# A change to a kernel

A Trainium2 kernel in raw Bass for eight cores. Each change is traced through the code before it is run; then its result is given, and at the end why.

## The inputs

From the reference program:

~~~python
kernel_name = 'mk_seq_postln_d1_jaxref_1024_720e92'
def setup_inputs(seed: int = 0):
    np.random.seed(seed)
    _w = jnp.asarray
    def _L0_attn_setup():
        import jax, jax.numpy as jnp
        import numpy as np
        EPS_LAM = 1e-08
        LN_EPS = 1e-05
        def _linear_recurrence(lam, values):
            B, T, D = values.shape
            a = jnp.broadcast_to(lam[None, None, :], (B, T, D))
            def combine(e1, e2):
                a1, b1 = e1
                a2, b2 = e2
                return (a1 * a2, a2 * b1 + b2)
            _, h = jax.lax.associative_scan(combine, (a, values), axis=1)
            return h
        key = jax.random.key(seed)
        ks = jax.random.split(key, 8)
        B, T, D = (8, 8192, 1024)
        x = jax.random.normal(ks[0], (B, T, D), dtype=jnp.float32)
        log_lambda_raw = jax.random.normal(ks[1], (D,), dtype=jnp.float32) * 0.5 - 1.0
        Wb = jax.random.normal(ks[2], (D, D), dtype=jnp.float32) / np.sqrt(D)
        bb = jnp.zeros((D,), dtype=jnp.float32)
        Wc = jax.random.normal(ks[3], (D, D), dtype=jnp.float32) / np.sqrt(D)
        bc = jnp.zeros((D,), dtype=jnp.float32)
        gamma = jnp.ones((D,), dtype=jnp.float32)
        beta = jnp.zeros((D,), dtype=jnp.float32)
        return {'x': x, 'log_lambda_raw': log_lambda_raw, 'Wb': Wb, 'bb': bb, 'Wc': Wc, 'bc': bc, 'gamma': gamma, 'beta': beta}
    _L0_attn_in = _L0_attn_setup()
    def _L0_ffn_setup():
        import jax, jax.numpy as jnp
        import numpy as np
        INT8_MAX = 127.0
        def _absmax_scale(x, axes):
            amax = jnp.max(jnp.abs(x), axis=axes, keepdims=True)
            return jnp.maximum(amax, 1e-12) / INT8_MAX
        key = jax.random.key(seed)
        k1, k2 = jax.random.split(key)
        lhs = jax.random.normal(k1, (4, 8192, 1024), dtype=jnp.float32)
        rhs = jax.random.normal(k2, (1024, 1024), dtype=jnp.float32)
        return {'lhs': lhs, 'rhs': rhs}
    _L0_ffn_in = _L0_ffn_setup()
    _d = {
        "L0_attn_x": _L0_attn_in["x"],
        "L0_attn_log_lambda_raw": _L0_attn_in["log_lambda_raw"],
        "L0_attn_Wb": _L0_attn_in["Wb"],
        "L0_attn_bb": _L0_attn_in["bb"],
        "L0_attn_Wc": _L0_attn_in["Wc"],
        "L0_attn_bc": _L0_attn_in["bc"],
        "L0_attn_gamma": _L0_attn_in["gamma"],
        "L0_attn_beta": _L0_attn_in["beta"],
        "L0_ffn_rhs": _L0_ffn_in["rhs"],
    }
    _x0 = _d["L0_attn_x"]
    _d["L0_attn_x"] = jax.random.normal(jax.random.fold_in(jax.random.key(seed), 1), (8, 8192, 1024), dtype=_x0.dtype)
    del _x0
    return _d
~~~

## The kernel

This version passes the check below.

~~~python
import contextlib
import numpy as np
import concourse.bass as bass
import concourse.mybir as mybir
from concourse.bass_utils import run_bass_kernel_spmd
F32 = mybir.dt.float32
BF16 = mybir.dt.bfloat16
AF = mybir.ActivationFunctionType
OP = mybir.AluOpType
AX = mybir.AxisListType
C23 = 12582912.0
C52 = 6755399441055744.0
LN_EPS = 1e-5
D = 1024
NDT = D // 128
CT = 256
def build_nc(T=8192):
    NT = T // 128
    NCH = T // CT
    NH = 2 * NCH
    nc = bass.Bass("TRN2", target_bir_lowering=False)
    xd = nc.dram_tensor("x", [T, D], F32, kind="ExternalInput")
    xTd = nc.dram_tensor("xT", [NH, 128, 4 * CT], F32, kind="ExternalInput")
    wbTd = nc.dram_tensor("wbT", [4, 128, NDT * 256], F32, kind="ExternalInput")
    wcTd = nc.dram_tensor("wcT", [D, D], F32, kind="ExternalInput")
    rhsTd = nc.dram_tensor("rhsT", [D, D], F32, kind="ExternalInput")
    lrd = nc.dram_tensor("lraw", [128, NDT], F32, kind="ExternalInput")
    bbd = nc.dram_tensor("bb", [128, NDT], F32, kind="ExternalInput")
    bcd = nc.dram_tensor("bc", [D], F32, kind="ExternalInput")
    gad = nc.dram_tensor("gamma", [D], F32, kind="ExternalInput")
    bed = nc.dram_tensor("beta", [D], F32, kind="ExternalInput")
    yd = nc.dram_tensor("y", [T, D], F32, kind="ExternalOutput")
    with contextlib.ExitStack() as stk:
        E = stk.enter_context
        def sbt(name, shape, dt=F32):
            return E(nc.sbuf_tensor(name, shape, dt))
        def sems(names):
            return [E(nc.semaphore(n)) for n in names.split()]
        wbh = sbt("wbh", [128, NDT * D], BF16)
        wbl = sbt("wbl", [128, NDT * D], BF16)
        wsh = sbt("wsh", [128, 7 * 4 * 512], BF16)
        wsl = sbt("wsl", [128, 7 * 4 * 512], BF16)
        qrs = sbt("qrs", [128, NDT * D], BF16)
        gam = sbt("gam", [128, D])
        bet = sbt("bet", [128, D])
        bcr = sbt("bcr", [128, D])
        csr = sbt("csr", [128, D])
        XT = [sbt(f"XT{i}", [128, 4 * CT]) for i in range(2)]
        xh = sbt("xh", [128, NDT * CT], BF16)
        xl = sbt("xl", [128, NDT * CT], BF16)
        gS = sbt("gS", [128, NDT * CT])
        car = sbt("car", [128, NDT])
        Sb = [sbt(f"Sb{i}", [128, 512]) for i in range(2)]
        ah = sbt("ah", [128, 7 * 512], BF16)
        al = sbt("al", [128, 7 * 512], BF16)
        pool = sbt("pool", [128, 8 * D])
        qb = [sbt(f"qb{i}", [128, D], BF16) for i in range(2)]
        qT = [sbt(f"qT{i}", [128, D], BF16) for i in range(2)]
        junk = sbt("junk", [128, D], BF16)
        idf = sbt("idf", [128, 128])
        small = sbt("small", [128, 64])
        stats = [sbt(f"stats{p}", [128, 32]) for p in range(4)]
        def pl(i, n=1):
            return pool[:, i * D:(i + n) * D]
        X = [pl(0), pl(1)]
        Z = [pl(2), pl(3), pl(4), pl(5)]
        Tb, Aq = pl(6), pl(7)
        def xrow(i):
            return X[i % 2] if i < NT - 2 else XT[i % 2][:]
        ST = [pl(2 * n, 2) for n in range(4)]
        RS = [csr[:], Z[2], Z[3], Tb, Aq, csr[:], Z[2], Z[3]]
        WT = [qrs[:].bitcast(F32)[:, i * 2048:(i + 1) * 2048] for i in range(2)]
        G = gS[:].rearrange("p (k t) -> p k t", k=NDT)
        def gq(tile, half):
            return G[:, half * 4:half * 4 + 4, tile * 128:tile * 128 + 128]
        def blocks(t):
            return t.rearrange("p (k t) -> p k t", k=4)
        def piece(w, r):
            return blocks(w[:, r * 512:(r + 1) * 512])
        PSRC = [gq(0, 0), blocks(Sb[0][:]), gq(0, 1), blocks(Sb[1][:]), gq(0, 1), gq(1, 0), gq(1, 1)]
        WP = [2, 4, 0, 5, 1, 3, 6]
        def wcomb(w, m, k):
            return w[:, (m * 4 + k) * 512:(m * 4 + k + 1) * 512]
        def wcombs(w, m0, m1, k):
            return w[:].rearrange("p (m k f) -> p m k f", m=7, k=4)[:, m0:m1, k, :]
        def col(o, w=1):
            return small[:, o:o + w]
        lamc, omc, bbc, nbb, csc, ics = (col(8 * j, 8) for j in range(6))
        wS, wN, cxc, i127, eps, chi, clo, ncx = (col(48 + j) for j in range(8))
        u12 = col(56, 4)
        SCI = {nm: j for j, nm in enumerate(
            ("szn0", "szn1", "mu1", "be1", "sq1", "va1", "rs1", "sr1", "mu2", "be2", "sq2", "va2", "rs2",
             "nm2", "am", "sro", "ivs", "sr2", "mu3", "be3", "sq3", "va3", "rs3", "nm3"))}
        def sc(i, nm):
            o = SCI[nm]
            return stats[i % 4][:, o:o + 1]
        ps1 = [E(nc.psum_tensor(f"psa{i}", [128, 512], F32)) for i in range(3)]
        ps2 = [E(nc.psum_tensor(f"psb{i}", [128, 512], F32)) for i in range(3)]
        ps3 = [E(nc.psum_tensor(f"psc{i}", [128, 512], F32)) for i in range(2)]
        ld_lam, ld_bb, ld_g, ld_be, ld_bc = sems("ld_lam ld_bb ld_g ld_be ld_bc")
        ld_wb = sems("ld_wb0 ld_wb1 ld_wb2 ld_wb3 ld_wb4")
        ld_wc = sems("ld_wc0 ld_wc1 ld_wc2 ld_wc3")
        ld_r = sems("ld_r0 ld_r1 ld_r2 ld_r3 ld_r4 ld_r5 ld_r6 ld_r7")
        ld_xT = sems("ld_xT0 ld_xT1")
        ld_x = sems("ld_x0 ld_x1")
        st_y = sems("st_y0 st_y1 st_y2 st_y3")
        g_iota, v_id, v_set, a_lam, v_om, a_wh, v_wl = sems("g_iota v_id v_set a_lam v_om a_wh v_wl")
        a_sc, v_T, a_cr, a_cs, v_cr, v_cs2 = sems("a_sc v_T a_cr a_cs v_cr v_cs2")
        v_bb, p_bc, v_bc = sems("v_bb p_bc v_bc")
        v_mx, v_cs, a_rA, v_rc, a_rq, p_cs, a_csr = sems("v_mx v_cs a_rA v_rc a_rq p_cs a_csr")
        ld_rT = sems("ld_rT0 ld_rT1")
        a_xh, g_xl, p_m1, v_scan, v_car, v_S, a_ph, g_pl = sems("a_xh g_xl p_m1 v_scan v_car v_S a_ph g_pl")
        g_xc, g_xb, p_m2, v_z, v_s1, v_t, a_s1, v_r1 = sems("g_xc g_xb p_m2 v_z v_s1 v_t a_s1 v_r1")
        v_s2, a_s2, a_nm2, a_n2, v_am, a_A, v_q = sems("v_s2 a_s2 a_nm2 a_n2 v_am a_A v_q")
        ld_qT = sems("ld_qT0 ld_qT1")
        p_m3, v_t3, v_r2, v_s3, a_s3, a_nm3, a_y = sems("p_m3 v_t3 v_r2 v_s3 a_s3 a_nm3 a_y")
        def quarter(w, n, k0=0, k1=NDT):
            return w[:].rearrange("p (k f) -> p k f", k=NDT)[:, k0:k1, n * 256:(n + 1) * 256]
        def stq(n, k0=0, k1=NDT):
            return ST[n].rearrange("p (k f) -> p k f", k=NDT)[:, k0:k1, :]
        with nc.Block() as blk:
            @blk.sync
            def _(e):
                def load_xT(m):
                    if m >= 2:
                        e.wait_ge(a_xh, m - 1)
                        e.wait_ge(g_xl, m - 1)
                    e.dma_start(XT[m % 2][:], xTd.ap()[m]).then_inc(ld_xT[m % 2], 16)
                def load_x(i):
                    if i >= NT - 2:
                        e.wait_ge(a_xh, i + 1)
                        e.wait_ge(g_xl, i + 1)
                    elif i >= 2:
                        e.wait_ge(v_r1, i - 1)
                    else:
                        wc_gone(0)
                    e.dma_start(xrow(i), bass.AP(xd, i * 128 * D, [[D, 128], [1, D]])).then_inc(ld_x[i % 2], 16)
                def load_wc(n):
                    e.wait_ge(v_wl, n + 1)
                    e.dma_start(ST[n].rearrange("p (k f) -> p k f", k=2),
                                bass.AP(wcTd, n * 128 * D, [[D, 128], [512 * D, 2], [1, D]])).then_inc(ld_wc[n], 16)
                def wc_gone(n):
                    e.wait_ge(a_cr, 2 * n + 2)
                    e.wait_ge(v_T, 4 * n + 4)
                    e.wait_ge(v_cr, 2 * n + 2)
                def load_r(j):
                    if 1 <= j < 5:
                        wc_gone(2 + (j - 1) // 2)
                    elif j >= 5:
                        e.wait_ge(a_rq, j - 4)
                    e.dma_start(RS[j], bass.AP(rhsTd, j * 128 * D, [[D, 128], [1, D]])).then_inc(ld_r[j], 16)
                def turn_r(j):
                    if j == 0:
                        e.wait_ge(a_cs, 4)
                        e.wait_ge(v_cs2, 4)
                    e.wait_ge(a_rq, j + 1)
                    e.dma_start_transpose(qrs[:].rearrange("p (k f) -> p k f", k=NDT)[:, :, j * 128:(j + 1) * 128],
                                          qT[j % 2][:]).then_inc(ld_rT[j % 2], 16)
                def turn_q(i):
                    if i >= 2:
                        e.wait_ge(p_m3, 2 * (i - 2) + 2)
                    else:
                        e.wait_ge(ld_rT[i], 64)
                    e.wait_ge(v_q, i + 1)
                    e.dma_start_transpose(qT[i % 2][:].rearrange("p (k f) -> p k f", k=NDT),
                                          qb[i % 2][:]).then_inc(ld_qT[i % 2], 16)
                def store_y(i):
                    e.wait_ge(a_y, i + 1)
                    e.dma_start(bass.AP(yd, i * 128 * D, [[D, 128], [1, D]]), Z[i % 4]).then_inc(st_y[i % 4], 16)
                load_xT(0)
                e.dma_start(ST[0][:, 0:1024], wbTd.ap()[0, :, 0:1024]).then_inc(ld_wb[0], 16)
                e.dma_start(ST[0][:, 1024:2048], wbTd.ap()[0, :, 1024:2048]).then_inc(ld_wb[4], 16)
                load_xT(1)
                for n in range(1, 4):
                    e.dma_start(ST[n], wbTd.ap()[n]).then_inc(ld_wb[n], 16)
                load_xT(2)
                load_xT(3)
                for n in range(4):
                    load_wc(n)
                load_r(0)
                load_xT(4)
                load_xT(5)
                e.dma_start(bcr[:], bass.AP(bcd, 0, [[0, 128], [1, D]])).then_inc(ld_bc, 16)
                load_x(0)
                e.dma_start(bet[:], bass.AP(bed, 0, [[0, 128], [1, D]])).then_inc(ld_be, 16)
                load_x(1)
                load_r(1)
                load_r(2)
                load_r(3)
                load_r(4)
                e.dma_start(gam[:], bass.AP(gad, 0, [[0, 128], [1, D]])).then_inc(ld_g, 16)
                for j in range(3):
                    turn_r(j)
                    load_r(5 + j)
                turn_r(3)
                turn_r(4)
                for c in range(NCH - 1):
                    if c > 1:
                        store_y(2 * c - 2)
                    load_x(2 * c + 2)
                    if c == 0:
                        turn_r(5)
                    if c + 3 < NCH:
                        load_xT(2 * c + 6)
                    if c == 0:
                        turn_r(6)
                    if c + 3 < NCH:
                        load_xT(2 * c + 7)
                    if c == 0:
                        turn_r(7)
                    if c == 1:
                        store_y(0)
                    turn_q(2 * c)
                    if c:
                        store_y(2 * c - 1)
                    load_x(2 * c + 3)
                    turn_q(2 * c + 1)
                turn_q(NT - 2)
                store_y(NT - 4)
                turn_q(NT - 1)
                for i in range(NT - 3, NT):
                    store_y(i)
                for r in range(4):
                    e.wait_ge(st_y[r], 16 * (NT // 4))
            @blk.gpsimd
            def _(e):
                e.iota(idf[:], [[1, 128]], channel_multiplier=0,
                       allow_small_or_imprecise_dtypes=True).then_inc(g_iota, 1)
                e.iota(junk[:, 0:128], [[0, 128]], channel_multiplier=1,
                       allow_small_or_imprecise_dtypes=True).then_inc(g_iota, 1)
                def x_lo(m):
                    c, h = m // 2, m % 2
                    e.wait_ge(a_xh, m + 1)
                    if c >= 2:
                        e.wait_ge(p_m1, 4 * c)
                    hi, lo = (ah, al) if c == 0 else (xh, xl)
                    e.tensor_tensor(lo[:, h * 1024:(h + 1) * 1024], XT[m % 2][:],
                                    hi[:, h * 1024:(h + 1) * 1024], OP.subtract).then_inc(g_xl, 1)
                def g_lo(c, r):
                    e.wait_ge(a_ph, 7 * c + r + 1)
                    e.tensor_tensor(piece(al, r), PSRC[r], piece(ah, r), OP.subtract).then_inc(g_pl, 1)
                def x_bc(i):
                    e.wait_ge(ld_x[i % 2], 16 * (i // 2 + 1))
                    if i < 2:
                        e.wait_ge(a_cr, 4)
                        e.wait_ge(v_T, 8)
                        e.wait_ge(v_cr, 4)
                        e.wait_ge(v_bc, 2)
                    elif i < 4:
                        e.wait_ge(a_rq, i + 5)
                    if i >= 4:
                        e.wait_ge(st_y[i % 4], 16 * (i // 4))
                    e.tensor_tensor(Z[i % 4], xrow(i), bcr[:], OP.add).then_inc(g_xc, 1)
                def x_beta(i):
                    e.wait_ge(g_xc, i + 1)
                    if i == 0:
                        e.wait_ge(ld_be, 16)
                    e.tensor_tensor(xrow(i), xrow(i), bet[:], OP.add).then_inc(g_xb, 1)
                for m in range(4):
                    x_lo(m)
                for r in range(7):
                    g_lo(0, r)
                x_bc(0)
                x_bc(1)
                x_beta(0)
                x_beta(1)
                for c in range(NCH - 1):
                    for r in range(3):
                        g_lo(c + 1, r)
                    if c + 2 < NCH:
                        x_lo(2 * c + 4)
                    g_lo(c + 1, 3)
                    g_lo(c + 1, 4)
                    if c + 2 < NCH:
                        x_lo(2 * c + 5)
                    g_lo(c + 1, 5)
                    g_lo(c + 1, 6)
                    for i in (2 * c + 2, 2 * c + 3):
                        x_bc(i)
                        x_beta(i)
            @blk.tensor
            def _(e):
                def mm1(c, g):
                    n = 4 * c + g
                    b = n % 3
                    hi, lo = (ah, al) if c == 0 else (xh, xl)
                    if g == 0:
                        e.wait_ge(a_xh, 2 * c + 1)
                    if n >= 3:
                        e.wait_ge(v_scan, 2 * (n - 3) + 2)
                    idx = 0
                    for t, (wt, xt) in enumerate(((wbh, hi), (wbl, hi), (wbh, lo))):
                        if t == 1 and c == 0:
                            e.wait_ge(v_wl, g + 1)
                        if t == 2 and g == 0:
                            e.wait_ge(g_xl, 2 * c + 2)
                        for kk in range(NDT):
                            if t == 0 and kk % 4 == 0 and c == 0:
                                e.wait_ge(a_wh, 1 + kk // 4 if g == 0 else g + 2)
                            if t == 0 and kk == 4 and g == 0:
                                e.wait_ge(a_xh, 2 * c + 2)
                            for jo in range(2):
                                j = 2 * g + jo
                                ins = e.matmul(ps1[b][:, jo * CT:(jo + 1) * CT],
                                               wt[:, kk * D + j * 128: kk * D + (j + 1) * 128],
                                               xt[:, kk * CT:(kk + 1) * CT],
                                               start=(idx == 0), stop=(idx == 47))
                                idx += 1
                    ins.then_inc(p_m1, 1)
                def bias_row(h):
                    idx = 0
                    for u, m, us in (((qT[0], 2, 2), (qT[1], 0, 4)), ((qT[0], 3, 2), (junk, 1, 6)))[h]:
                        e.wait_ge(v_bb, us)
                        for t, (uo, wt) in enumerate(((0, wsh), (512, wsh), (0, wsl))):
                            for kk in range(4):
                                if m == 2 and t == 0:
                                    e.wait_ge(a_cr, 2 * kk + 2)
                                if m == 2 and t == 2:
                                    e.wait_ge(v_cr, 2 * kk + 1)
                                if m == 0 and t == 2:
                                    e.wait_ge(v_cr, 2 * kk + 2)
                                if m == 3 and t == 0:
                                    e.wait_ge(a_cs, kk + 1)
                                if m == 3 and t == 2:
                                    e.wait_ge(v_cs2, kk + 1)
                                ins = e.matmul(ps3[h][:], u[:, uo + kk * 128:uo + (kk + 1) * 128],
                                               wcomb(wt, m, kk), start=(idx == 0), stop=(idx == 23))
                                idx += 1
                    ins.then_inc(p_bc, 1)
                def scale_row():
                    e.wait_ge(v_cs, 16)
                    e.wait_ge(v_bc, 2)
                    e.wait_ge(v_id, 1)
                    for j in range(NDT):
                        ins = e.transpose(ps3[j // 4][:, (j % 4) * 128:(j % 4 + 1) * 128],
                                          csc[:, j:j + 1].broadcast_to([128, 128]), idf[:])
                    ins.then_inc(p_cs, 1)
                def prod(c, r):
                    bank = ps2[(0, 1, 2, 0, 1, 0, 2)[r]]
                    if c or r >= 3:
                        e.wait_ge(v_z, 8 * c + (-1, -3, 0, 1, 2, 4, 3)[r])
                    e.wait_ge(a_ph, 7 * c + r + 1)
                    idx = 0
                    for t, (gt, wt) in enumerate(((ah, wsh), (ah, wsl), (al, wsh))):
                        if t == 2:
                            e.wait_ge(g_pl, 7 * c + r + 1)
                        for kk in range(4):
                            ins = e.matmul(bank[:], gt[:, r * 512 + kk * 128:r * 512 + (kk + 1) * 128],
                                           wcomb(wt, WP[r], kk),
                                           start=(idx == 0 and r in (0, 1, 2, 6)),
                                           stop=(idx == 11), skip_group_check=True)
                            idx += 1
                    ins.then_inc(p_m2, 1)
                def mm3(i, h, ps=ps3):
                    if i == 0:
                        e.wait_ge(a_csr, h + 1)
                        e.wait_ge(ld_rT[0], 64)
                        e.wait_ge(ld_rT[1], 64)
                    elif i == NT - 2:
                        e.wait_ge(v_scan, 8 * NCH)
                    elif i == NT - 1:
                        e.wait_ge(v_t3, 2 * (i - 2) + h + 1)
                    else:
                        e.wait_ge(v_t3, 2 * (i - 1) + h + 1)
                    e.wait_ge(ld_qT[i % 2], 16 * (i // 2 + 1))
                    for kk in range(NDT):
                        ins = e.matmul(ps[h][:], qT[i % 2][:, kk * 128:(kk + 1) * 128],
                                       qrs[:, kk * D + h * 512: kk * D + (h + 1) * 512],
                                       start=(kk == 0), stop=(kk == NDT - 1))
                    ins.then_inc(p_m3, 1)
                for g in range(4):
                    mm1(0, g)
                for g in range(3):
                    mm1(1, g)
                bias_row(0)
                for c in range(NCH - 1):
                    mm1(c + 1, 3)
                    for r in range(3):
                        prod(c, r)
                        if c == 0 and r == 0:
                            bias_row(1)
                    if c == 1:
                        mm3(0, 0)
                        mm3(0, 1)
                    prod(c, 3)
                    prod(c, 4)
                    if c:
                        mm3(2 * c - 1, 0)
                        mm3(2 * c - 1, 1)
                    prod(c, 5)
                    prod(c, 6)
                    if c + 2 < NCH:
                        mm1(c + 2, 0)
                        mm1(c + 2, 1)
                        if c == 0:
                            scale_row()
                        mm1(c + 2, 2)
                        if c:
                            mm3(2 * c, 0)
                            mm3(2 * c, 1)
                for r in range(5):
                    prod(NCH - 1, r)
                mm3(NT - 4, 0)
                mm3(NT - 4, 1)
                prod(NCH - 1, 5)
                prod(NCH - 1, 6)
                mm3(NT - 3, 0)
                mm3(NT - 3, 1)
                mm3(NT - 2, 0, ps1)
                mm3(NT - 2, 1, ps1)
                mm3(NT - 1, 0)
                mm3(NT - 1, 1)
            @blk.vector
            def _(e):
                def w_lo(n):
                    e.wait_ge(a_wh, n + 2)
                    e.tensor_tensor(quarter(wbl, n), stq(n), quarter(wbh, n), OP.subtract).then_inc(v_wl, 1)
                def wc_sums(n):
                    b, t, om = ST[n], WT[n % 2], omc[:, n:n + 1]
                    e.wait_ge(a_sc, n + 1)
                    if n >= 2:
                        e.wait_ge(a_cs, n - 1)
                        e.wait_ge(v_cs2, n - 1)
                    e.scalar_tensor_tensor(t[:, 0:512], b[:, 512:1024], om, b[:, 1536:2048],
                                           OP.mult, OP.subtract).then_inc(v_T, 1)
                    e.wait_ge(v_T, 4 * n + 1)
                    e.scalar_tensor_tensor(t[:, 1024:1536], b[:, 0:512], om, t[:, 0:512],
                                           OP.mult, OP.subtract).then_inc(v_T, 1)
                    e.wait_ge(v_T, 4 * n + 2)
                    e.tensor_tensor(t[:, 512:1024], b[:, 1536:2048], t[:, 1024:1536], OP.subtract).then_inc(v_T, 1)
                    e.tensor_tensor(t[:, 1536:2048], b[:, 1024:1536], t[:, 1024:1536], OP.subtract).then_inc(v_T, 1)
                def wc_lo_raw(n):
                    e.wait_ge(a_cr, 2 * n + 2)
                    e.scalar_tensor_tensor(wcomb(wsl, 2, n), ST[n][:, 0:512], omc[:, n:n + 1], wcomb(wsh, 2, n),
                                           OP.mult, OP.subtract).then_inc(v_cr, 1)
                    e.tensor_tensor(wcombs(wsl, 0, 2, n), ST[n][:, D:2 * D].rearrange("p (m f) -> p m f", m=2),
                                    wcombs(wsh, 0, 2, n), OP.subtract).then_inc(v_cr, 1)
                def wc_lo_sum(n):
                    e.wait_ge(a_cs, n + 1)
                    e.wait_ge(v_T, 4 * n + 4)
                    e.tensor_tensor(wcombs(wsl, 3, 7, n), WT[n % 2].rearrange("p (m f) -> p m f", m=4),
                                    wcombs(wsh, 3, 7, n), OP.subtract).then_inc(v_cs2, 1)
                def bc_add(h):
                    e.wait_ge(p_bc, h + 1)
                    if h == 0:
                        e.wait_ge(ld_bc, 16)
                    e.tensor_tensor(bcr[:, h * 512:(h + 1) * 512], ps3[h][:],
                                    bcr[:, h * 512:(h + 1) * 512], OP.add).then_inc(v_bc, 1)
                def rhs_max(j):
                    e.wait_ge(ld_r[j], 16)
                    e.tensor_reduce(csc[:, j:j + 1], RS[j], AX.X, OP.max,
                                    apply_absolute_value=True).then_inc(v_mx, 1)
                    e.wait_ge(v_mx, j + 1)
                    e.tensor_scalar(csc[:, j:j + 1], csc[:, j:j + 1], 1e-12, i127, OP.max, OP.mult).then_inc(v_cs, 1)
                    e.wait_ge(v_cs, 2 * j + 1)
                    e.reciprocal(ics[:, j:j + 1], csc[:, j:j + 1]).then_inc(v_cs, 1)
                def rhs_clip(j):
                    e.wait_ge(a_rA, j + 1)
                    e.tensor_scalar(RS[j], RS[j], chi, clo, OP.min, OP.max).then_inc(v_rc, 1)
                def scan(n):
                    c, g = n // 4, n % 4
                    e.wait_ge(p_m1, n + 1)
                    if c:
                        e.wait_ge(a_ph, 7 * c - 1 + g // 2)
                        e.wait_ge(g_pl, 7 * c - 1 + g // 2)
                        e.wait_ge(v_car, c)
                    for jo in range(2):
                        j = 2 * g + jo
                        e.tensor_tensor_scan(gS[:, j * CT:(j + 1) * CT],
                                             lamc[:, j:j + 1].broadcast_to([128, CT]),
                                             ps1[n % 3][:, jo * CT:(jo + 1) * CT],
                                             car[:, j:j + 1] if c else nbb[:, j:j + 1],
                                             OP.mult, OP.add).then_inc(v_scan, 1)
                def carry(c):
                    e.wait_ge(v_scan, 8 * c + 8)
                    e.tensor_copy(car[:].unsqueeze(2), G[:, :, CT - 1:CT]).then_inc(v_car, 1)
                def sum1(c):
                    e.wait_ge(v_scan, 8 * c + 8)
                    e.tensor_tensor(blocks(Sb[0][:]), gq(1, 0), gq(1, 1), OP.add).then_inc(v_S, 1)
                def sum2(c):
                    e.wait_ge(v_S, 4 * c + 1)
                    e.tensor_tensor(blocks(Sb[1][:]), blocks(Sb[0][:]), gq(0, 0), OP.subtract).then_inc(v_S, 1)
                    e.wait_ge(v_car, c + 1)
                    e.tensor_tensor(gq(1, 0), gq(1, 0), gq(0, 0), OP.subtract).then_inc(v_S, 1)
                def sum4(c):
                    e.wait_ge(v_S, 4 * c + 2)
                    e.wait_ge(a_ph, 7 * c + 3)
                    e.wait_ge(g_pl, 7 * c + 3)
                    e.tensor_tensor(gq(0, 1), gq(0, 1), blocks(Sb[1][:]), OP.subtract).then_inc(v_S, 1)
                def evac(c, n):
                    r, bank, tile, half = ((0, 0, 0, 0), (1, 1, 1, 1), (2, 2, 0, 0), (3, 0, 0, 1), (4, 1, 0, 1),
                                           (5, 0, 1, 0), (5, 0, 1, 1), (6, 2, 1, 0))[n]
                    i = 2 * c + tile
                    e.wait_ge(p_m2, 7 * c + r + 1)
                    zh = Z[i % 4][:, half * 512:(half + 1) * 512]
                    if n in (0, 1, 3, 5):
                        e.wait_ge(g_xc, i + 1)
                        e.tensor_tensor(zh, ps2[bank][:], zh, OP.add).then_inc(v_z, 1)
                    else:
                        e.wait_ge(v_z, 8 * c + (0, 0, 1, 0, 4, 0, 2, 6)[n])
                        e.scalar_tensor_tensor(zh, ps2[bank][:], 1.0, zh, OP.mult, OP.add,
                                               accum_out=sc(i, f"szn{half}")).then_inc(v_z, 1)
                def mean_bias(mu, be, vsem, n):
                    e.wait_ge(vsem, n)
                    e.scalar_tensor_tensor(be, mu, mu, eps, OP.mult, OP.subtract, reverse1=True).then_inc(vsem, 1)
                def norm1_t(i):
                    if i == 0:
                        e.wait_ge(a_rq, 4)
                    e.wait_ge(v_z, 8 * (i // 2) + (8 if i % 2 else 5))
                    e.tensor_scalar(sc(i, "mu1"), sc(i, "szn0"), sc(i, "szn1"), -1.0 / D,
                                    OP.add, OP.mult).then_inc(v_s1, 1)
                    mean_bias(sc(i, "mu1"), sc(i, "be1"), v_s1, 2 * i + 1)
                    if i == 0:
                        e.wait_ge(ld_g, 16)
                    e.scalar_tensor_tensor(Tb, Z[i % 4], sc(i, "mu1"), gam[:], OP.add, OP.mult).then_inc(v_t, 1)
                def norm1_r(i):
                    e.wait_ge(v_t, i + 1)
                    e.wait_ge(a_s1, 3 * i + 3)
                    e.wait_ge(g_xb, i + 1)
                    e.scalar_tensor_tensor(Z[i % 4], Tb, sc(i, "rs1"), xrow(i), OP.mult, OP.add,
                                           accum_out=sc(i, "sr1")).then_inc(v_r1, 1)
                    e.wait_ge(v_r1, i + 1)
                    e.tensor_scalar(sc(i, "mu2"), sc(i, "sr1"), -1.0 / D, None, OP.mult).then_inc(v_s2, 1)
                    mean_bias(sc(i, "mu2"), sc(i, "be2"), v_s2, 2 * i + 1)
                def absmax(i):
                    e.wait_ge(a_n2, i + 1)
                    e.tensor_reduce(sc(i, "am"), Z[i % 4], AX.X, OP.max, apply_absolute_value=True).then_inc(v_am, 1)
                    e.wait_ge(v_am, 3 * i + 1)
                    e.tensor_scalar(sc(i, "sro"), sc(i, "am"), 1e-12, i127, OP.max, OP.mult).then_inc(v_am, 1)
                    e.wait_ge(v_am, 3 * i + 2)
                    e.reciprocal(sc(i, "ivs"), sc(i, "sro")).then_inc(v_am, 1)
                def q_round(i):
                    e.wait_ge(a_A, i + 1)
                    if i >= 2:
                        e.wait_ge(ld_qT[i % 2], 16 * (i // 2))
                    e.tensor_scalar(qb[i % 2][:], Aq, cxc, None, OP.subtract).then_inc(v_q, 1)
                def mm3_evac(i, ps=ps3):
                    for h in range(2):
                        e.wait_ge(p_m3, 2 * i + h + 1)
                        if h == 0:
                            e.wait_ge(v_am, 3 * i + 2)
                            e.wait_ge(a_csr, 2)
                        e.scalar_tensor_tensor(Tb[:, h * 512:(h + 1) * 512], ps[h][:], sc(i, "sro"),
                                               csr[:, h * 512:(h + 1) * 512], OP.mult, OP.mult).then_inc(v_t3, 1)
                    e.wait_ge(v_t3, 2 * i + 2)
                    e.wait_ge(a_A, i + 1)
                    e.scalar_tensor_tensor(Z[i % 4], Tb, 1.0, Z[i % 4], OP.mult, OP.add,
                                           accum_out=sc(i, "sr2")).then_inc(v_r2, 1)
                    e.wait_ge(v_r2, i + 1)
                    e.tensor_scalar(sc(i, "mu3"), sc(i, "sr2"), -1.0 / D, None, OP.mult).then_inc(v_s3, 1)
                    mean_bias(sc(i, "mu3"), sc(i, "be3"), v_s3, 2 * i + 1)
                e.memset(wS, 1.0).then_inc(v_set, 1)
                e.memset(i127, 127.0).then_inc(v_set, 1)
                e.memset(eps, LN_EPS).then_inc(v_set, 1)
                e.wait_ge(v_set, 3)
                e.reciprocal(i127, i127).then_inc(v_set, 1)
                e.tensor_scalar(wS, wS, C52, C52, OP.add, OP.subtract).then_inc(v_set, 1)
                e.wait_ge(v_set, 5)
                e.tensor_scalar(wN, wS, -1.0, 1.0, OP.mult, OP.add).then_inc(v_set, 1)
                e.tensor_scalar(cxc, wS, C52, C23, OP.mult, OP.bypass).then_inc(v_set, 1)
                e.wait_ge(v_set, 7)
                e.scalar_tensor_tensor(cxc, wN, C23, cxc, OP.mult, OP.add).then_inc(v_set, 1)
                e.wait_ge(v_set, 8)
                e.tensor_scalar(chi, cxc, 127.0, None, OP.add).then_inc(v_set, 1)
                e.tensor_scalar(clo, cxc, -127.0, None, OP.add).then_inc(v_set, 1)
                e.tensor_scalar(ncx, cxc, -1.0, None, OP.mult).then_inc(v_set, 1)
                e.wait_ge(g_iota, 2)
                e.tensor_tensor(idf[:], idf[:], junk[:, 0:128], OP.is_equal).then_inc(v_id, 1)
                w_lo(0)
                e.wait_ge(a_lam, 1)
                e.tensor_scalar(omc, lamc, -1.0, 1.0, OP.mult, OP.add).then_inc(v_om, 1)
                w_lo(1)
                e.wait_ge(v_om, 1)
                e.tensor_scalar(ics, omc, 1e-30, None, OP.max).then_inc(v_om, 1)
                e.wait_ge(v_om, 2)
                e.reciprocal(ics, ics).then_inc(v_om, 1)
                e.wait_ge(v_om, 3)
                e.wait_ge(ld_bb, 16)
                e.tensor_tensor(bbc, bbc, ics, OP.mult).then_inc(v_om, 1)
                e.wait_ge(v_om, 4)
                e.tensor_scalar(nbb, bbc, -1.0, None, OP.mult).then_inc(v_om, 1)
                e.wait_ge(v_om, 5)
                e.tensor_tensor(u12, bbc[:, 0:4], bbc[:, 4:8], OP.add).then_inc(v_om, 1)
                w_lo(2)
                e.wait_ge(v_om, 6)
                e.wait_ge(v_id, 1)
                e.wait_ge(v_set, 11)
                scan(0)
                w_lo(3)
                scan(1)
                wc_sums(0)
                scan(2)
                scan(3)
                carry(0)
                sum1(0)
                sum2(0)
                for n, (u, dst) in enumerate(((bbc[:, 0:4], qT[0]), (bbc[:, 4:8], qT[1]), (u12, junk))):
                    ub = u.unsqueeze(2).broadcast_to([128, 4, 128])
                    e.tensor_copy(blocks(dst[:, 0:512]), ub).then_inc(v_bb, 1)
                    e.wait_ge(v_bb, 2 * n + 1)
                    e.tensor_tensor(blocks(dst[:, 512:1024]), ub, blocks(dst[:, 0:512]), OP.subtract).then_inc(v_bb, 1)
                wc_lo_raw(0)
                wc_sums(1)
                sum4(0)
                wc_lo_raw(1)
                wc_lo_sum(0)
                scan(4)
                wc_sums(2)
                wc_lo_raw(2)
                wc_lo_sum(1)
                wc_sums(3)
                wc_lo_raw(3)
                scan(5)
                wc_lo_sum(2)
                wc_lo_sum(3)
                rhs_max(0)
                bc_add(0)
                scan(6)
                bc_add(1)
                rhs_max(1)
                scan(7)
                carry(1)
                sum1(1)
                rhs_clip(0)
                evac(0, 0)
                sum2(1)
                rhs_max(2)
                evac(0, 1)
                rhs_clip(1)
                rhs_max(3)
                evac(0, 2)
                rhs_clip(2)
                rhs_max(4)
                evac(0, 3)
                rhs_clip(3)
                sum4(1)
                evac(0, 4)
                norm1_t(0)
                rhs_clip(4)
                norm1_r(0)
                rhs_max(5)
                evac(0, 5)
                evac(0, 6)
                rhs_max(6)
                rhs_clip(5)
                absmax(0)
                evac(0, 7)
                rhs_max(7)
                rhs_clip(6)
                norm1_t(1)
                rhs_clip(7)
                q_round(0)
                norm1_r(1)
                scan(8)
                absmax(1)
                scan(9)
                q_round(1)
                scan(10)
                for c in range(1, NCH - 1):
                    a, b = 2 * c, 2 * c + 1
                    scan(4 * c + 7)
                    carry(c + 1)
                    sum1(c + 1)
                    evac(c, 0)
                    sum2(c + 1)
                    evac(c, 1)
                    evac(c, 2)
                    if c == 1:
                        mm3_evac(0)
                    evac(c, 3)
                    sum4(c + 1)
                    evac(c, 4)
                    norm1_t(a)
                    norm1_r(a)
                    mm3_evac(a - 1)
                    evac(c, 5)
                    evac(c, 6)
                    absmax(a)
                    evac(c, 7)
                    if c + 2 == NCH:
                        break
                    norm1_t(b)
                    q_round(a)
                    norm1_r(b)
                    scan(4 * c + 8)
                    absmax(b)
                    scan(4 * c + 9)
                    q_round(b)
                    scan(4 * c + 10)
                    mm3_evac(a)
                evac(NCH - 1, 0)
                norm1_t(NT - 3)
                q_round(NT - 4)
                evac(NCH - 1, 1)
                norm1_r(NT - 3)
                evac(NCH - 1, 2)
                evac(NCH - 1, 3)
                absmax(NT - 3)
                evac(NCH - 1, 4)
                norm1_t(NT - 2)
                q_round(NT - 3)
                norm1_r(NT - 2)
                mm3_evac(NT - 4)
                evac(NCH - 1, 5)
                evac(NCH - 1, 6)
                evac(NCH - 1, 7)
                absmax(NT - 2)
                norm1_t(NT - 1)
                q_round(NT - 2)
                norm1_r(NT - 1)
                mm3_evac(NT - 3)
                absmax(NT - 1)
                q_round(NT - 1)
                mm3_evac(NT - 2, ps1)
                mm3_evac(NT - 1)
            @blk.scalar
            def _(e):
                def x_hi(m):
                    c, h = m // 2, m % 2
                    e.wait_ge(ld_xT[m % 2], 16 * (m // 2 + 1))
                    if c >= 2:
                        e.wait_ge(p_m1, 4 * c)
                    hi = ah if c == 0 else xh
                    e.copy(hi[:, h * 1024:(h + 1) * 1024], XT[m % 2][:]).then_inc(a_xh, 1)
                def w_hi(n):
                    if n == 0:
                        for k0 in (0, 4):
                            e.wait_ge(ld_wb[k0], 16)
                            e.copy(quarter(wbh, 0, k0, k0 + 4), stq(0, k0, k0 + 4)).then_inc(a_wh, 1)
                    else:
                        e.wait_ge(ld_wb[n], 16)
                        e.copy(quarter(wbh, n), stq(n)).then_inc(a_wh, 1)
                def wc_scale(n):
                    e.wait_ge(ld_wc[n], 16)
                    if n == 0:
                        e.wait_ge(v_om, 1)
                    e.activation(ST[n][:, D:2 * D], ST[n][:, D:2 * D], AF.Copy,
                                 scale=omc[:, n + 4:n + 5]).then_inc(a_sc, 1)
                def wc_hi_raw(n):
                    e.wait_ge(a_sc, n + 1)
                    e.copy(wcombs(wsh, 0, 2, n), ST[n][:, D:2 * D].rearrange("p (m f) -> p m f", m=2)).then_inc(a_cr, 1)
                    e.activation(wcomb(wsh, 2, n), ST[n][:, 0:512], AF.Copy, scale=omc[:, n:n + 1]).then_inc(a_cr, 1)
                def wc_hi_sum(n):
                    e.wait_ge(v_T, 4 * n + 4)
                    e.copy(wcombs(wsh, 3, 7, n), WT[n % 2].rearrange("p (m f) -> p m f", m=4)).then_inc(a_cs, 1)
                def g_hi(c, r):
                    if c:
                        e.wait_ge(p_m2, 7 * (c - 1) + r + 1)
                    elif r == 0:
                        e.wait_ge(p_m1, 4)
                    if r == 0:
                        e.wait_ge(v_scan, 8 * c + 4)
                    elif r in (2, 6):
                        e.wait_ge(v_scan, 8 * c + 8)
                    else:
                        e.wait_ge(v_S, 4 * c + {1: 1, 3: 2, 5: 3, 4: 4}[r])
                    e.copy(piece(ah, r), PSRC[r]).then_inc(a_ph, 1)
                def rhs_A(j):
                    e.wait_ge(v_cs, 2 * j + 2)
                    e.activation(RS[j], RS[j], AF.Identity, bias=cxc, scale=ics[:, j:j + 1]).then_inc(a_rA, 1)
                def rhs_q(j):
                    e.wait_ge(v_rc, j + 1)
                    if j < 2:
                        e.wait_ge(p_bc, 2)
                    else:
                        e.wait_ge(ld_rT[j % 2], 16 * (j // 2))
                    e.activation(qT[j % 2][:], RS[j], AF.Identity, bias=ncx, scale=1.0).then_inc(a_rq, 1)
                def rstd(i, t, vsem, asem):
                    sq, be, va, rs = (sc(i, x + t) for x in ("sq", "be", "va", "rs"))
                    e.wait_ge(asem, 3 * i + 1)
                    e.wait_ge(vsem, 2 * i + 2)
                    e.activation(va, sq, AF.Ln, bias=be, scale=1.0 / D).then_inc(asem, 1)
                    e.wait_ge(asem, 3 * i + 2)
                    e.activation(rs, va, AF.Exp, bias=0.0, scale=-0.5).then_inc(asem, 1)
                def norm1(i):
                    e.wait_ge(v_z, 8 * (i // 2) + (8 if i % 2 else 5))
                    e.activation(junk[:], Z[i % 4], AF.Square, accum_out=sc(i, "sq1")).then_inc(a_s1, 1)
                    rstd(i, "1", v_s1, a_s1)
                def norm2(i):
                    e.wait_ge(v_r1, i + 1)
                    e.activation(junk[:], Z[i % 4], AF.Square, accum_out=sc(i, "sq2")).then_inc(a_s2, 1)
                    rstd(i, "2", v_s2, a_s2)
                    e.wait_ge(a_s2, 3 * i + 3)
                    e.activation(sc(i, "nm2"), sc(i, "mu2"), AF.Copy, scale=sc(i, "rs2")).then_inc(a_nm2, 1)
                    e.wait_ge(a_nm2, i + 1)
                    e.activation(Z[i % 4], Z[i % 4], AF.Identity, bias=sc(i, "nm2"),
                                 scale=sc(i, "rs2")).then_inc(a_n2, 1)
                def scale_q(i):
                    e.wait_ge(a_n2, i + 1)
                    e.wait_ge(v_am, 3 * i + 3)
                    if i:
                        e.wait_ge(v_q, i)
                    else:
                        e.wait_ge(a_rq, 5)
                    e.activation(Aq, Z[i % 4], AF.Identity, bias=cxc, scale=sc(i, "ivs")).then_inc(a_A, 1)
                def norm3(i):
                    e.wait_ge(v_r2, i + 1)
                    e.activation(junk[:], Z[i % 4], AF.Square, accum_out=sc(i, "sq3")).then_inc(a_s3, 1)
                    rstd(i, "3", v_s3, a_s3)
                    e.wait_ge(a_s3, 3 * i + 3)
                    e.activation(sc(i, "nm3"), sc(i, "mu3"), AF.Copy, scale=sc(i, "rs3")).then_inc(a_nm3, 1)
                    e.wait_ge(a_nm3, i + 1)
                    e.activation(Z[i % 4], Z[i % 4], AF.Identity, bias=sc(i, "nm3"),
                                 scale=sc(i, "rs3")).then_inc(a_y, 1)
                e.dma_start(lamc, lrd.ap()).then_inc(ld_lam, 16)
                e.dma_start(bbc, bbd.ap()).then_inc(ld_bb, 16)
                x_hi(0)
                e.wait_ge(ld_lam, 16)
                e.activation(lamc, lamc, AF.Sigmoid).then_inc(a_lam, 1)
                w_hi(0)
                x_hi(1)
                w_hi(1)
                w_hi(2)
                x_hi(2)
                w_hi(3)
                x_hi(3)
                wc_scale(0)
                wc_hi_raw(0)
                wc_scale(1)
                wc_hi_sum(0)
                wc_hi_raw(1)
                for r in range(4):
                    g_hi(0, r)
                wc_scale(2)
                wc_hi_raw(2)
                wc_hi_sum(1)
                for r in range(4, 7):
                    g_hi(0, r)
                wc_scale(3)
                wc_hi_raw(3)
                wc_hi_sum(2)
                wc_hi_sum(3)
                rhs_A(0)
                rhs_A(1)
                x_hi(4)
                x_hi(5)
                g_hi(1, 0)
                rhs_q(0)
                g_hi(1, 1)
                rhs_A(2)
                rhs_q(1)
                g_hi(1, 2)
                rhs_A(3)
                rhs_q(2)
                g_hi(1, 3)
                rhs_A(4)
                rhs_q(3)
                norm1(0)
                g_hi(1, 4)
                rhs_q(4)
                norm2(0)
                rhs_A(5)
                g_hi(1, 5)
                rhs_A(6)
                rhs_q(5)
                scale_q(0)
                g_hi(1, 6)
                rhs_A(7)
                rhs_q(6)
                norm1(1)
                rhs_q(7)
                norm2(1)
                scale_q(1)
                e.wait_ge(p_cs, 1)
                e.wait_ge(a_rq, 6)
                for h in range(2):
                    e.copy(csr[:, h * 512:(h + 1) * 512], ps3[h][:]).then_inc(a_csr, 1)
                for c in range(1, NCH - 1):
                    a, b = 2 * c, 2 * c + 1
                    if c > 1:
                        norm3(a - 2)
                    if c + 2 < NCH:
                        x_hi(2 * c + 4)
                        x_hi(2 * c + 5)
                    for r in range(4):
                        g_hi(c + 1, r)
                    norm1(a)
                    if c == 1:
                        norm3(0)
                    g_hi(c + 1, 4)
                    norm2(a)
                    g_hi(c + 1, 5)
                    scale_q(a)
                    g_hi(c + 1, 6)
                    norm1(b)
                    norm3(a - 1)
                    norm2(b)
                    scale_q(b)
                norm1(NT - 2)
                norm2(NT - 2)
                norm3(NT - 4)
                scale_q(NT - 2)
                norm1(NT - 1)
                norm2(NT - 1)
                norm3(NT - 3)
                scale_q(NT - 1)
                norm3(NT - 2)
                norm3(NT - 1)
    return nc
def kernel(L0_attn_x, L0_attn_log_lambda_raw, L0_attn_Wb, L0_attn_bb,
           L0_attn_Wc, L0_attn_bc, L0_attn_gamma, L0_attn_beta, L0_ffn_rhs):
    B, T, _ = L0_attn_x.shape
    nc = build_nc(T=T)
    nc.finalize()
    def quarters(w):
        return np.ascontiguousarray(np.asarray(w).T.reshape(NDT, 128, 4, 256).transpose(2, 1, 0, 3)).reshape(4, 128, -1)
    def halves(x):
        x = x.reshape(T // CT, CT, 2, 4, 128).transpose(0, 2, 4, 3, 1)
        return np.ascontiguousarray(x).reshape(T // CT * 2, 128, 4 * CT)
    base = {
        "wbT": quarters(L0_attn_Wb),
        "wcT": np.ascontiguousarray(np.asarray(L0_attn_Wc).T),
        "rhsT": np.ascontiguousarray(np.asarray(L0_ffn_rhs).T),
        "lraw": np.ascontiguousarray(np.asarray(L0_attn_log_lambda_raw).reshape(NDT, 128).T),
        "bb": np.ascontiguousarray(np.asarray(L0_attn_bb).reshape(NDT, 128).T),
        "bc": np.ascontiguousarray(np.asarray(L0_attn_bc)),
        "gamma": np.ascontiguousarray(np.asarray(L0_attn_gamma)),
        "beta": np.ascontiguousarray(np.asarray(L0_attn_beta)),
    }
    x = np.asarray(L0_attn_x)
    in_maps = [dict(base, x=np.ascontiguousarray(x[b]), xT=halves(x[b]))
               for b in range(B)]
    res = run_bass_kernel_spmd(nc, in_maps, core_ids=list(range(B)))
    return np.stack([np.asarray(res.results[b]["y"]) for b in range(B)], axis=0)
~~~

## The check

Each version is built for the chip and then run in the instruction-level simulator with its race detector on. The run must end, and the outputs must be finite and agree with the reference within bounds. A version can fail by a data race, a semaphore race, a deadlock, NaN or inf, wrong values, a read of memory that it has not written, or a refusal by the build. The simulator fills memory that was never written with NaN and refuses most reads of bytes that still belong to an earlier tile.

## Change 1, to the kernel above

~~~diff
--- before.py
+++ after.py
@@ -195,8 +195,6 @@
                 turn_r(3)
                 turn_r(4)
                 for c in range(NCH - 1):
-                    if c > 1:
-                        store_y(2 * c - 2)
                     load_x(2 * c + 2)
                     if c == 0:
                         turn_r(5)
@@ -208,8 +206,8 @@
                         load_xT(2 * c + 7)
                     if c == 0:
                         turn_r(7)
-                    if c == 1:
-                        store_y(0)
+                    if c:
+                        store_y(2 * c - 2)
                     turn_q(2 * c)
                     if c:
                         store_y(2 * c - 1)
@@ -379,9 +377,9 @@
                         prod(c, r)
                         if c == 0 and r == 0:
                             bias_row(1)
-                    if c == 1:
-                        mm3(0, 0)
-                        mm3(0, 1)
+                    if c:
+                        mm3(2 * c - 2, 0)
+                        mm3(2 * c - 2, 1)
                     prod(c, 3)
                     prod(c, 4)
                     if c:
@@ -395,9 +393,6 @@
                         if c == 0:
                             scale_row()
                         mm1(c + 2, 2)
-                        if c:
-                            mm3(2 * c, 0)
-                            mm3(2 * c, 1)
                 for r in range(5):
                     prod(NCH - 1, r)
                 mm3(NT - 4, 0)
@@ -665,8 +660,7 @@
                     sum2(c + 1)
                     evac(c, 1)
                     evac(c, 2)
-                    if c == 1:
-                        mm3_evac(0)
+                    mm3_evac(a - 2)
                     evac(c, 3)
                     sum4(c + 1)
                     evac(c, 4)
@@ -687,7 +681,6 @@
                     scan(4 * c + 9)
                     q_round(b)
                     scan(4 * c + 10)
-                    mm3_evac(a)
                 evac(NCH - 1, 0)
                 norm1_t(NT - 3)
                 q_round(NT - 4)
@@ -867,16 +860,13 @@
                     e.copy(csr[:, h * 512:(h + 1) * 512], ps3[h][:]).then_inc(a_csr, 1)
                 for c in range(1, NCH - 1):
                     a, b = 2 * c, 2 * c + 1
-                    if c > 1:
-                        norm3(a - 2)
                     if c + 2 < NCH:
                         x_hi(2 * c + 4)
                         x_hi(2 * c + 5)
                     for r in range(4):
                         g_hi(c + 1, r)
                     norm1(a)
-                    if c == 1:
-                        norm3(0)
+                    norm3(a - 2)
                     g_hi(c + 1, 4)
                     norm2(a)
                     g_hi(c + 1, 5)
~~~

### Trace

1. Hunks in order, with NT=64, NCH=32 and c running 0..30 (1..30 on vector and scalar).
 - Sync: `store_y(2 * c - 2)` leaves the head of the iteration and now follows the `load_xT` pair for every c≥1. Touches Z, a_y, st_y.
 - Tensor: `mm3(2 * c - 2, ·)` runs between prod(c,2) and prod(c,3) for every c≥1. Touches ps3, qT, p_m3.
 - Tensor: the `mm3(2 * c, ·)` pair after mm1(c+2,2) is removed.
 - Vector: `mm3_evac(a - 2)` follows evac(c,2) in every trip. Touches Tb, Z, stats, v_t3, v_r2, v_s3.
 - Vector: the tail `mm3_evac(a)` is removed.
 - Scalar: `norm3(a - 2)` follows norm1(a) in every trip. Touches Z, junk, a_s3, a_nm3, a_y.

2. Is every tile still covered once, in order? The old mm3 sequence was 0, 1, 2 at c=1, then 3, 4, up to 58 at c=29, then 59. The new one is 0,1 at c=1; 2,3 at c=2; 28,29 at c=15; 58,59 at c=30; then 60..63 after the loop. mm3_evac, norm3 and store_y give the same list. At c=30 the vector `break` comes after both evacuations. Counts agree: p_m3 is 2i+2 after tile i, and a_y is i+1.

3. Can mm3(2c-2) block the tensor queue at its new place? It waits `v_t3, 2 * (i - 1) + h + 1` with i=2c-2, so it needs mm3_evac(2c-3), which vector runs in trip c-1. It also waits `ld_qT[i % 2]`, from turn_q(2c-2) in sync trip c-1. For c=2: v_t3≥3 and 4 come from mm3_evac(1) in trip 1, and turn_q(2) is in sync trip 1. For c=30: mm3(58) needs mm3_evac(57) and turn_q(58), both in trip 29. At c=1, i=0 uses a_csr and ld_rT as before. Satisfied from earlier trips.

4. Does sync trip c-1 reach turn_q(2c-2)? Ahead of it stand load_x(2c), two load_xT calls and store_y(2c-4). load_xT(2c+5) needs x_lo(2c+3), which follows g_lo(c,4), which needs g_hi(c,4). On scalar that follows norm3(2c-4), which needs mm3_evac(2c-4), placed in vector trip c-1 after evac(c-1,2). That evacuation needs mm3(2c-4), which stands in tensor trip c-1 and relies on trip c-2. The a_y wait of store_y(2c-4) is met by that same norm3. No edge points back to turn_q(2c-2) itself.

5. Is there a cycle inside one trip between tensor, vector and scalar? prod(c,0..2) need v_z 8c-1, (none above) 8c-3, and 8c, all from trip c-1. Then mm3(2c-2) runs, then prod(c,3), which needs `v_z` 8c+1 from evac(c,0), ahead of mm3_evac on vector. Vector does evac 0,1,2, mm3_evac(2c-2), then evac(c,3), which waits for prod(c,3). mm3(2c-1) after prod(c,4) needs v_t3 from mm3_evac(2c-2), already passed. Scalar g_hi(c+1,3) needs prod(c,3) and sum2(c+1), which vector runs before evac(c,1). norm1(a) needs v_z 8c+5 from evac(c,4); norm3(2c-2) needs v_r2 from before it. sum4(c+1) needs g_hi(c+1,2), ahead of norm1 on scalar. Acyclic.

6. Does the later store starve Z? `x_bc(2c+2)` waits st_y for tile 2c-2. store_y(2c-2) needs norm3(2c-2) in scalar trip c. Pool has by then issued all g_lo(c+1,·) and both x_lo calls, so the scans 4c+8..4c+10, which need g_pl up to 7c+14, do not wait on x_bc. The first user of x_bc(2c+2) is evac(c+1,0), next trip. At c=30: x_bc(62) needs st_y[2]≥240, stores 2,6,...,58, fifteen of them; store_y(58) stands before turn_q(60). x_bc(63) needs store_y(59) and load_x(63), behind turn_q(60), whose q_round(60) precedes evac(31,1). evac(31,0) needs only x_bc(62). The tail drains.

7. Does any access rely on the removed store wait before load_x(2c+2)? For i<62, `e.wait_ge(v_r1, i - 1)` asks for norm1_r(2c), which itself waited g_xb and so g_xc and ld_x. X is free and its earlier increments have been consumed. For i=62 the waits are a_xh and g_xl at 63, covering both readers of XT[0].
 The ld_x[0] semaphore deserves a question: can load_x(62) count towards x_bc(60)'s wait of 496? Previously a_y≥59 stood in front; norm3(58) there reached back through mm3_evac(58), q_round(59) and scan(126) to g_lo(30,6), but not to x_bc(60). Now turn_q(59) stands in front, with v_q≥60, i.e. q_round(59), after scan(125). Neither chain contains x_bc(60), so the removed wait did not supply that ordering. Both loads leave the same sync queue; the Trainium skill says completion is not FIFO there, so this spot keeps some doubt, with a slightly earlier issue as the only difference.

8. Shared buffers. Tb: before mm3_evac(2c-2) the last reader is norm1_r(2c-1), whose completion vector awaits by `v_r1, i + 1`; afterwards the v_r2 wait closes Tb before norm1_t(2c). Z[(2c-2)%4]: a_A≥2c-1 closes scale_q's read, and evac in trip c uses the other pair of slots. stats: `sro` of tile 2c-2 is rewritten by absmax(2c+2) in trip c+1, after its read; mu3 and be3 are rewritten by mm3_evac(2c+2), which waits a_A from scale_q(2c+2), behind norm3(2c-2) on scalar.

9. PSUM and qT. ps3[h] is rewritten only after v_t3 of the prior tile; no other access shares those banks in the loop, and ps1/ps2 keep their own v_scan and v_z waits. turn_q(2c) waits `p_m3, 2 * (i - 2) + 2` = 4c-2, that is mm3(2c-2) in tensor trip c, so qT is not overwritten under the later matmul.

10. Weighing. The delayed mm3 stage keeps its tile order, every wait points to an earlier trip or an earlier place, and no operand changed. The riskiest new access is the later matmul read of qT beside the next transpose, closed by turn_q's p_m3 wait; the residual doubt is load_x(62) on ld_x[0]. A pass is forecast.

Verdict before the run: it passes the check (chance of passing: 88 in 100).

### Result

The version failed with a semaphore race.

~~~text
SemaphoreRace: SP (I-717) increments semaphore 124:ld_x0 from 496 to 512 and is not ordered after Pool (I-1682)'s wait for it >= 496, which can be met by SP (I-702) (incremented it to 496) and also by this update: on hardware the wait may pass after either.
~~~

## Trying a fix

Semaphore race: `load_x(62)` takes `ld_x0` from 496 to 512; nothing orders it after `x_bc(60)`'s wait for 496 or `load_x(60)`'s increments. Its `a_xh` and `g_xl` waits for 63 stop at `x_lo(62)`, before `x_bc(60)` on Pool. Step 7 clears the removed wait wrongly: `store_y(58)` waited `a_y` 59, hence `norm3(58)`, `mm3_evac(58)`, `mm3(58)` and `turn_q(58)`'s completion, likely accepted as covering `load_x(60)`, issued earlier on that queue. Moving `store_y(2 * c - 2)` below `load_x(2 * c + 2)` removed it; `turn_q(59)` reaches only `mm3(57)`. A repair must order the load after `x_bc(i - 2)`; that add raises `g_xc` to `i - 1`. Waiting in `load_x` keeps the moved store and gives `load_x(63)` the same guard. Earlier loads have `v_r1`.

~~~diff
--- before.py
+++ after.py
@@ -129,4 +129,5 @@
                 def load_x(i):
                     if i >= NT - 2:
+                        e.wait_ge(g_xc, i - 1)
                         e.wait_ge(a_xh, i + 1)
                         e.wait_ge(g_xl, i + 1)
~~~

`g_xc` reaches 61 only after `x_bc(60)` passed its wait for 496, and 62 only after `x_bc(61)`, so both late loads are ordered directly. The new risk is a deadlock. `x_bc(60)` and `x_bc(61)` need `load_x(60)`, `load_x(61)` and fifteen stores each, up to `store_y(56)` and `store_y(57)`, all issued in sync trip 29 before `load_x(62)`. No operand or count changes, so a pass is likely; a hidden second race remains possible. Chance of passing: 93 in 100.

The patched version passed the check.

The pass confirms that waiting for `x_bc(60)` cures the reported race; the patched version was not run on a chip. It gives up an overlap: `load_x(62)` waits for that add.
"A repair must" is too strong: order after `load_x(60)`'s increments would serve. "`turn_q(59)` reaches only `mm3(57)`": its `v_q` wait reaches `q_round(59)`. "Earlier loads have `v_r1`": only tiles 2 to 61. Trip 29 issues the fifteenth stores, not all.

## Why change 1 failed

An increment that a wait did not count is safe when ordered after that wait, or after the increments that it counted; either is enough. The patch supplies the first.

Before the change, the second is the likely protection. `turn_q(58)` stands behind `load_x(60)` on the sync queue, and `mm3(58)` waits for its full completion. The Trainium skill's DMA page says that a semaphore increment lands only after every earlier write from the same engine. On a chip that covers `load_x(60)` only on the engines that `turn_q(58)` also uses. How the check models this is not shown by its message.

The same page adds that two transfers in flight on one semaphore can fill each other's count. In the changed version nothing that `load_x(62)` waits for is ordered after the completion of `load_x(60)`, so on a chip `x_bc(60)` could read X[0] stale.

The trace in hindsight. Step 7 draws a wrong conclusion. It named the very pair, then closed it with "Neither chain contains x_bc(60), so the removed wait did not supply that ordering" and called the rest "a slightly earlier issue". The first half is true, but the second does not follow: order after `load_x(60)`'s own increments would also do, and step 7 did not follow the old chain through `mm3(58)`'s wait on `ld_qT` to `turn_q(58)`, issued after that load. With neither order found in the new version, the pair was a finding.

Comparing `wait_ge(v_r1, i - 1)` with the `NT - 2` branch shows that the last loads lack the consumer's completion. `load_x(63)` is sound even without the patch: `turn_q(60)` needs `q_round(60)`, behind evac(30,5), which waits for `g_xc` 62. In the patched version both loads have the guard.

Step 10 ranked the qT read above this open spot. Step 9's "no other access shares those banks in the loop" is also false for tensor trip 0, where `bias_row(1)` and `scale_row` write ps3; it does no harm, since `mm3(0)` waits for `a_csr`.

To carry over. When a wait is removed from in front of a DMA, or moved behind it, check in every trip, with care where the DMA's own guards differ, that each reused semaphore's increment is ordered after the previous count's consumer or after the increments which that consumer counted. An ordering that no line supplies is a finding, not a residue.
